# A change to a kernel

A Trainium2 kernel in raw Bass. Each change is traced through the code before it is run; then its result is given, and at the end why.

## The inputs

The reference program's inputs, by name, type and shape:

~~~text
x: float32 [64, 32, 128]
ctx_1024: float32 [64, 257, 128]
L0_xattn_Wv: float32 [128, 128]
L0_xattn_Wk: float32 [128, 128]
L0_xattn_Wq: float32 [128, 128]
L0_xattn_Wo: float32 [128, 128]
L0_xattn_bo: float32 [128]
L0_attn_W_dkv: float32 [128, 32]
L0_attn_W_uk: float32 [32, 512]
L0_attn_W_uv: float32 [32, 512]
L0_attn_W_dq: float32 [128, 64]
L0_attn_W_uq: float32 [64, 512]
L0_attn_W_qr: float32 [64, 256]
L0_attn_W_kr: float32 [128, 32]
L0_attn_W_out: float32 [512, 128]
L0_attn_idx_wq: float32 [128, 256]
L0_attn_idx_wk: float32 [128, 64]
L0_attn_idx_w: float32 [4]
L0_attn_raw_delta: float32 [16]
L0_ffn_w_router: float32 [8, 128]
L0_ffn_w_gate: float32 [8, 352, 128]
L0_ffn_w_up: float32 [8, 352, 128]
L0_ffn_w_down: float32 [8, 128, 352]
~~~

## The kernel

This version passes the check below. Parts that the changes do not touch are left out, as marked.

~~~python
import concourse.bass as bass
from concourse import mybir
from contextlib import ExitStack
import math
F32 = mybir.dt.float32
F32R = mybir.dt.float32r
I32 = mybir.dt.int32
ALU = mybir.AluOpType
ACT = mybir.ActivationFunctionType
AX = mybir.AxisListType
B, L, D = 64, 32, 128
S = 257
SP = 258
KC = 128
XH, XD = 16, 8
G = 4
T = B * L // 128
NH, DH, DR = 8, 64, 32
CKV, CQ = 32, 64
E, I = 8, 352
# ... lines 21 to 23 left out
TILES = (2 * B * L + E * 127) // 128
# ... lines 25 to 27 left out
def bc(ap, shape):
    return ap.broadcast_to(shape)
def f(ap):
# ... lines 31 to 37 stand in the diff
        def sb(name, shape, dt=F32, stack=held):
            return stack.enter_context(nc.sbuf_tensor(name, shape, dt))
        def sem(name):
            return held.enter_context(nc.semaphore(name))
        X = sb("X", [128, T, D])
        I128 = sb("I128", [128, 128])
        mean = sb("mean", [128, T])
        var = sb("var", [128, T])
        rstd = sb("rstd", [128, T])
# ... lines 47 to 55 stand in the diff
        BM = sb("BM", [128, 4])
        wrT = sb("wrT", [128, E])
        rank = sb("rank", [128, E])
        GW = sb("GW", [128, E * IP])
        UW = sb("UW", [128, E * IP])
        DW = sb("DW", [128, E * IC * D])
        RC = sb("RC", [128, routing.shape[1]])
        first = ExitStack()
        XL = sb("XL", [128, T, D], F32, first)
        XLT = sb("XLT", [128, T * 128], F32, first)
        CR = sb("CR", [128, 4, S], F32, first)
        KS = sb("KS", [128, 2, S], F32, first)
        V = sb("V", [KC, 4, 2, D], F32, first)
# ... lines 69 to 73 left out
        VLB = sb("VLB", [128, B, D], F32, first)
# ... lines 75 to 86 left out
        cpos, spos = sb("cpos", [128, 16], F32, first), sb("spos", [128, 16], F32, first)
        uqT = sb("uqT", [DH, NH, CQ], F32, first)
        ukT = sb("ukT", [DH, NH, CKV], F32, first)
        uvT = sb("uvT", [DH, NH, CKV], F32, first)
        woutS = PT[0:DH, :, :].rearrange("p a n -> p (a n)").rearrange("p (h d) -> p h d", h=NH)
        first.close()
# ... lines 93 to 117 stand in the diff
        xeT = sb("xeT", [128, T * 128])
        tk = sb("tk", [128, 6, T, E])
        tm = sb("tm", [128, 5, T])
# ... lines 121 to 126 left out
        before = sb("before", [128, E, E])
# ... lines 128 to 133 left out
        full, inner, tile_of, slot = (sb(n, [128, N2]) for n in ("full", "inner", "tile_of", "slot"))
        SA = sb("SA", [128, N2, 128])
        SE_ = sb("SE_", [128, N2, TILES])
        SV = sb("SV", [128, N2, 2, TILES])
# ... lines 138 to 146 left out
        PS = held.enter_context(nc.psum_tensor("PS", [128, 8, 512], F32))
        bank = [PS[:, i, :] for i in range(8)]
        in_x = [sem(f"in_x{n}") for n in range(4)]
        in_ident, in_sa, in_wqk, in_attn, in_moe, in_rot = (sem("in_" + n) for n in ("ident", "sa", "wqk", "attn", "moe", "rot"))
        in_ctx = [sem(f"in_ctx{j}") for j in range(4)]
        ln_step, std_ready, ln_out = sem("ln_step"), sem("std_ready"), sem("ln_out")
        x1_stats, x2_stats = sem("x1_stats"), sem("x2_stats")
# ... lines 154 to 158 left out
        absorbed, absorbed_out = sem("absorbed"), sem("absorbed_out")
        wqr_in = sem("wqr_in")
# ... lines 161 to 163 left out
        in_last, vl_proj, vl_copied, vl_stored, in_vl = (sem(n) for n in ("in_last", "vl_proj", "vl_copied", "vl_stored", "in_vl"))
        p_turned, pt_act, pt_dve, i_spread, r_turned, r_copied = (sem("p_turned"), sem("pt_act"), sem("pt_dve"),
            sem("i_spread"), sem("r_turned"), sem("r_copied"))
# ... lines 167 to 175 stand in the diff
            "gate_w", "up_w", "gate", "up", "silu", "hidden", "down", "ys", "summed", "out")}
        gathered = [sem(f"gathered{n}") for n in range(XRING)]
        scattered = [sem(f"scattered{n}") for n in range(YRING)]
        in_y = [sem(f"in_y{n}") for n in range(4)]
        stored = sem("stored")
        def owners_of(engine, own, s):
            _, got = nc.values_load_multi_w_load_instructions(offset[0:1, s:min(s + 4, TILES)], engines=[engine],
                                                              min_val=0, max_val=IP * (E - 1))
            own.extend(got)
        at = 0
        parts = {}
        for name, width in (("earlier", 128), ("ones", 128), ("tile_earlier", 128), ("per_expert", E), ("column", 128),
                            ("tile", TILES), ("spare", TILES), ("fills", T - 1), ("starts", T), ("row", N2), ("lower", E * E)):
# ... lines 189 to 198 stand in the diff
            def step(ins):
                ins.then_inc(ln_step, 1)
                done[0] += 1
                return done[0]
            half, dif, dev = lnt[:, 0, :], lnt[:, 1, :], lnt[:, 2, :]
            step(v.tensor_tensor(half, ST[:, :, 1], ST[:, :, 4], ALU.add))
# ... lines 205 to 220 left out
        def _(sp):
# ... lines 222 to 228 left out
            for dst, src in ((WqS, wq), (WkS, wk), (WvS, wv), (WoS, wo), (HM, head_mask)):
                sp.dma_start(dst[:, :], src).then_inc(in_wqk, 16)
            sp.dma_start(boB[:, :], bc(bo.unsqueeze(0), [128, D])).then_inc(in_wqk, 16)
            def load_ctx(k, j):
                if not isinstance(k, int) or k >= 4:
                    sp.wait_ge(v_proj, k - 3)
                sp.dma_start(CR[:, j, :], ctxT[:, bass.ds(k * S, S)]).then_inc(in_ctx[j], 16)
            for j in range(4):
                load_ctx(j, j)
# ... lines 238 to 245 stand in the diff
            for n in range(4):
                own = v_last[16 * n:16 * n + 16, :].unsqueeze(0)
                sp.dma_start(VLB[:, 16 * n:16 * n + 16, :], bc(own, [128, 16, D])).then_inc(in_vl, 16)
            for j in range(4):
                load_ctx(4 + j, j)
            sp.dma_start(GW[:, :], w_gate).then_inc(in_moe, 16)
            sp.dma_start(UW[:, :], w_up).then_inc(in_moe, 16)
            sp.dma_start(DW[:, :], w_down).then_inc(in_moe, 16)
# ... lines 254 to 274 left out
        def _(g):
# ... lines 276 to 281 left out
            def last_key(k, j):
# ... lines 283 to 285 left out
                own = VLB[:, bass.ds(k, 1), :].rearrange("p b (g d) -> p (b g) d", g=G)
                g.tensor_tensor(PL[:, j % 2, :, :], own, bc(PR[:, j % 2, :, S - 1:S], [128, G, L]), ALU.mult).then_inc(last_ready, 1)
            def spread_inverses(k, j):
# ... lines 289 to 291 left out
                shape = [128, G, 4, XD]
                g.tensor_tensor(RI[:, j % 2, :, :].rearrange("p g (h d) -> p g h d", d=XD), bc(BM[:, :].unsqueeze(1).unsqueeze(3), shape),
                                bc(rinv[:, :].unsqueeze(2).unsqueeze(3), shape), ALU.mult).then_inc(i_spread, 1)
            def sum_heads(k, j, unit):
# ... lines 296 to 302 left out
                g.tensor_tensor(OT[:, L * j:L * j + L], O2[:, 0, :], O2[:, 1, :], ALU.add).then_inc(o_summed, 1)
            def step(k, j, unit, last=False):
                last_key(k, j)
                spread_inverses(k, j)
                if not last:
# ... lines 308 to 315 stand in the diff
            g.wait_ge(ln_out, T)
            for n in range(4):
                s = slice(4 * n, 4 * n + 4)
                g.tensor_tensor(X[:, s, :], X[:, s, :], bc(boB[:, :].unsqueeze(1), [128, 4, D]), ALU.add).then_inc(x_biased, 1)
            g.wait_ge(q_scaled, 4)
            g.wait_ge(in_vl, 64)
            for k in range(4):
                step(k, k, 0)
            with g.Fori(1, T - 1) as i:
                for j in range(4):
                    step(4 * i + j, j, i)
# ... lines 327 to 349 stand in the diff
                g.tensor_tensor(SV[:, s, 1, :], SE_[:, s, :],
                                bc(WT[:, n, :].unsqueeze(2), [128, T, TILES]), ALU.mult).then_inc(c["weighed"], 1)
# ... lines 352 to 354 left out
            def gather(s):
                g.indirect_dma_start(XG[:, s % XRING, :], None, x_table[:, :],
                                     bass.IndirectOffsetOnAxis(IDX[:, s:s + 1], 0)).then_inc(gathered[s % XRING], 16)
# ... lines 358 to 369 left out
        def _(a):
# ... lines 371 to 401 left out
            def exps(k, j):
# ... lines 403 to 406 left out
                for gr in range(G):
                    a.wait_ge(max_ready, 4 * k + gr + 1)
                    src, bias = bank[gr][:, 0:S], nmax[:, gr:gr + 1]
# ... lines 410 to 415 left out
            def step(k, j, last=False):
                if not last or k + 1 < B:
                    exps(k + 1, j + 1)
                turned_copy(k)
                if not last or k + 3 < B:
                    k_copy(k + 3, j + 3)
                if not last or k + 2 < B:
                    v_copy(k + 2, (j + 2) % 4)
# ... lines 424 to 428 left out
            for k in range(4):
                step(k, k)
            with a.Fori(1, T - 1) as i:
                for j in range(4):
# ... lines 433 to 485 stand in the diff
                a.activation(xeT[:, 512 * n:512 * n + 512], bank[n][:, :], ACT.Copy).then_inc(c["xeT"], 1)
            for n in range(4):
                copied(n)
            a.wait_ge(c["pair"], 1)
            a.activation(WT[:, 0, :], tm[:, 4, :], ACT.Sigmoid, scale=-1.0).then_inc(c["w_out"], 1)
            a.activation(WT[:, 1, :], tm[:, 4, :], ACT.Sigmoid).then_inc(c["w_out"], 1)
            a.wait_ge(c["totals"], 1)
            a.activation(TOT[:, :], bank[6][:, 0:128], ACT.Copy).then_inc(c["tot_out"], 1)
# ... lines 494 to 503 left out
            own = []
# ... lines 505 to 520 left out
        def _(v):
# ... lines 522 to 581 left out
            def residual(unit):
                v.wait_ge(wo_done, unit + 1)
                xt = X[:, bass.ds(unit, 1), :].rearrange("p t d -> p (t d)")
# ... lines 585 to 587 left out
            def step(k, j, unit, last=False):
                invert_sums(k, j)
                if not last or k + 1 < B:
                    maxima(k + 1)
                if not isinstance(k, int) or k >= 1:
                    own_blocks(k - 1)
                if j == 1 and (not isinstance(unit, int) or unit >= 1):
                    residual(unit - 1)
                turned_copy(k)
# ... lines 597 to 604 left out
            with v.Fori(1, T - 1) as i:
                for j in range(4):
                    step(4 * i + j, j, i)
            for k in range(B - 4, B):
                step(k, k % 4, T - 1, True)
            own_blocks(B - 1)
# ... lines 611 to 710 stand in the diff
                v.tensor_scalar(xe[:, t, :], X[:, t, :], mean[:, t:t + 1], rstd[:, t:t + 1], ALU.subtract, ALU.mult).then_inc(c["xe"], 1)
            n = [0]
            def did(ins):
                n[0] += 1
                ins.then_inc(c["tk"], 1)
                return n[0]
            def small_step(ins):
                v.wait_ge(c["tk"], did(ins))
# ... lines 719 to 817 left out
        def _(t):
            t.wait_ge(in_ident, 16)
            def turn_x(n):
                for m in range(4):
                    t.wait_ge(ln_out, 4 * n + m + 1)
                    ins = t.transpose(bank[n][:, 128 * m:128 * m + 128], XL[:, 4 * n + m, :], I128[:, :])
# ... lines 824 to 831 left out
            for n in range(1, 4):
                turn_x(n)
# ... lines 834 to 840 stand in the diff
                t.wait_ge(v_copied, 2)
                for h in range(NH):
                    hp, r = h // 2, h % 2
                    ins = t.matmul(bank[6][32 * hp:32 * hp + 32, 128 * r:128 * r + 128], uvT[:, h, :], woutS[:, h, :], start=True, stop=True)
                ins.then_inc(absorbed, 1)
# ... lines 846 to 854 left out
            def project_values(k, j):
# ... lines 856 to 859 left out
                for ch in range(2):
                    ins = t.matmul(bank[6][:, D * ch:D * ch + D], CR[:, j, KC * ch:KC * ch + KC], WvS[:, :], start=True, stop=True)
                ins.then_inc(v_proj, 1)
            def score(k, j):
# ... lines 864 to 867 left out
                for gr in range(G):
                    rows = slice(32 * gr, 32 * gr + 32)
# ... lines 870 to 898 left out
            def step(k, j, unit, last=False):
                if not last or k + 1 < B:
                    score(k + 1, j + 1)
                if not isinstance(k, int) or k >= 1:
                    if last and j == 2:
                        t.wait_ge(x1_ready, unit)
                    weigh(k - 1, (j - 1) % 4)
                    if j == 1 and (not isinstance(unit, int) or unit >= 1):
                        project_out(unit - 1)
                    turn_inverses(k - 1, (j - 1) % 4)
                turn(k, j, 0)
                turn(k, j, 1)
                if not last or k + 2 < B:
                    project_values(k + 2, (j + 2) % 4)
                if not last or k + 3 < B:
                    project_keys(k + 3, j + 3, unit)
# ... lines 915 to 921 left out
            for k in range(4):
                if k == 0:
                    t.wait_ge(absorbed_out, 2)
                step(k, k, 0)
            with t.Fori(1, T - 1) as i:
                for j in range(4):
                    step(4 * i + j, j, i)
            for k in range(B - 4, B):
# ... lines 930 to 1011 stand in the diff
                    ins = t.matmul(bank[4][:, E * m:E * m + E], xeT[:, 128 * m:128 * m + 128], wrT[:, :], start=True, stop=True)
                ins.then_inc(c["logits"], 1)
            for n in range(4):
                for m in range(4):
                    t.wait_ge(c["xe"], 4 * n + m + 1)
                    ins = t.transpose(bank[n][:, 128 * m:128 * m + 128], xe[:, 4 * n + m, :], I128[:, :])
                ins.then_inc(c["turned"], 1)
# ... lines 1019 to 1028 left out
            for q in range(N2):
# ... lines 1030 to 1034 left out
                ins = t.matmul(bank[7][:, 128:128 + 2 * TILES], SA[:, q, :], SV[:, q, :, :].rearrange("p a s -> p (a s)"),
# ... lines 1036 to 1073 left out
def kernel(x, ctx_1024, L0_xattn_Wv, L0_xattn_Wk, L0_xattn_Wq, L0_xattn_Wo, L0_xattn_bo, L0_attn_W_dkv, L0_attn_W_uk,
# ... lines 1075 to 1086 left out
    rows = (np.arange(2)[None, :, None] * B * L + np.arange(T)[None, None, :] * 128 + p[:, None, None] - 2 * B * L).reshape(128, N2)
    routing = np.concatenate([
# ... lines 1089 to 1094 left out
        same(128 * np.arange(1, T)), same(128 * np.arange(T)), rows.astype(np.float32),
        same((np.arange(E)[None, :] < np.arange(E)[:, None]).astype(np.float32)),
    ], axis=1)
    arrays = {
        "x": a(x).reshape(B * L, D),
        "ctxT": a(ctx_1024).transpose(2, 0, 1).reshape(D, B * S),
# ... lines 1101 to 1107 stand in the diff
        "w_uvT": a(L0_attn_W_uv).reshape(CKV, NH, DH).transpose(2, 1, 0),
        "w_qr": a(L0_attn_W_qr).reshape(CQ, NH, DR),
        "w_out": a(L0_attn_W_out).reshape(NH, DH, D).transpose(1, 0, 2),
        "raw_delta": a(L0_attn_raw_delta),
# ... lines 1112 to 1125 left out
    aps = {n: nc.dram_tensor(n, v.shape, mybir.dt.from_np(v.dtype), kind="ExternalInput").ap() for n, v in arrays.items()}
    aps["out"] = nc.dram_tensor("out", (B * L, D), F32, kind="ExternalOutput").ap()
    aps["v_last"] = nc.dram_tensor("v_last", (B, D), F32, kind="Internal").ap()
    aps["x_table"] = nc.dram_tensor("x_table", (B * L, D), F32, kind="Internal").ap()
# ... lines 1130 to 1133 left out
~~~

## The check

Each version is built for the chip and then run in the instruction-level simulator with its race detector on. The run must end, and the outputs must be finite and agree with the reference within bounds. A version can fail by a data race, a semaphore race, a deadlock, NaN or inf, wrong values, a read of memory that it has not written, or a refusal by the build. The simulator fills memory that was never written with NaN and refuses most reads of bytes that still belong to an earlier tile.

## Change 1, to the kernel above

~~~diff
--- before.py
+++ after.py
@@ -31,7 +31,7 @@
     return ap.bitcast(F32)
 def counts(value):
     return not isinstance(value, int) or value > 0
-def build(nc, x, ctxT, ctx_last, v_last, wq, wk, wv, wo, bo, w_dq, w_kv, w_uqT, w_ukT, w_uvT, w_qr, w_out, raw_delta,
+def build(nc, x, ctxT, ctx_last, v_last, wq, wk, wv, wo, bo, w_dqT, w_kv, w_uqT, w_ukT, w_uvT, w_qr, w_out, raw_delta,
           w_router, w_gate, w_up, w_down, ident, head_mask, cos_pos, sin_pos, own_sequence, expert_rank, routing, x_table, y_table, out):
     held = ExitStack()
     with held:
@@ -47,9 +47,12 @@
         std = sb("std", [128, T])
         ST = sb("ST", [128, T, 6])
         lnt = sb("lnt", [128, 4, T])
-        WkvS = sb("WkvS", [128, CKV + DR])
-        WdqS = sb("WdqS", [128, CQ])
+        WdqT = sb("WdqT", [CQ, 128])
         WA = sb("WA", [CQ, NH, 2, 32])
+        WQK = sb("WQK", [128, 2, NH + 1, 32])
+        KB = sb("KB", [128, 2, 4, 2, 32])
+        CKB = sb("CKB", [128, 3, 2, 132])
+        shift = sb("shift", [128, T])
         Wvo = sb("Wvo", [128, 2, D])
         cosT = sb("cosT", [128, 16])
         sinT = sb("sinT", [128, 16])
@@ -93,25 +96,20 @@
         second = ExitStack()
         xl = sb("xl", [128, 2, 128], F32, second)
         xlT = sb("xlT", [128, 2, 128], F32, second)
-        cqT = sb("cqT", [CQ, 2, 128], F32, second)
-        RR = sb("RR", [128, 2, 9, 32], F32, second)
-        AB = sb("AB", [128, 2, 9, 32], F32, second)
-        EX = sb("EX", [128, 2, 9, 32], F32, second)
-        LG = sb("LG", [128, 2, 9, 32], F32, second)
-        SPL = sb("SPL", [128, 2, 9, 2, 16], F32, second)
-        MC = sb("MC", [128, 2, 9, 2, 16], F32, second)
-        MS = sb("MS", [128, 2, 9, 2, 16], F32, second)
-        TT = sb("TT", [128, 2, 10, 2, 32], F32, second)
-        XT = sb("XT", [128, 2, 5, 128], F32, second)
-        SS = sb("SS", [128, 2, 8, 32], F32, second)
-        SD = sb("SD", [128, 2, 8, 32], F32, second)
-        SE = sb("SE", [128, 2, 8, 32], F32, second)
-        SN = sb("SN", [128, 2, 8, 32], F32, second)
-        PTb = sb("PTb", [128, 2, 8, 32], F32, second)
-        CKB = sb("CKB", [128, 2, 4, 32], F32, second)
-        nm8 = sb("nm8", [128, 2, 8], F32, second)
-        s8 = sb("s8", [128, 2, 8], F32, second)
-        r8 = sb("r8", [128, 2, 8], F32, second)
+        AB = sb("AB", [128, 18, 32], F32, second)
+        EX = sb("EX", [128, 18, 32], F32, second)
+        LG = sb("LG", [128, 18, 32], F32, second)
+        SPL = sb("SPL", [128, 18, 2, 16], F32, second)
+        MC = sb("MC", [128, 18, 2, 16], F32, second)
+        MS = sb("MS", [128, 18, 2, 16], F32, second)
+        TT = sb("TT", [128, 2, 18, 2, 32], F32, second)
+        XT = sb("XT", [128, 2, 4, 4, 32], F32, second)
+        SD = sb("SD", [128, 16, 32], F32, second)
+        SE = sb("SE", [128, 2, 2, 128], F32, second)
+        PTb = sb("PTb", [128, 2, 2, 128], F32, second)
+        nm = sb("nm", [128, 16], F32, second)
+        inv = sb("inv", [128, 2, 2, 4], F32, second)
+        ON = sb("ON", [128, 2, 2, 4, 32], F32, second)
         OS = sb("OS", [128, 2, 2, 128], F32, second)
         second.close()
         xe = sb("xe", [128, T, 128])
@@ -167,9 +165,9 @@
         pv_done, o_masked, o_halved, o_summed, wo_done, x1_ready = (sem("pv_done"), sem("o_masked"), sem("o_halved"),
             sem("o_summed"), sem("wo_done"), sem("x1_ready"))
         b = {n: sem("b_" + n) for n in (
-            "xl", "turned", "xlT", "cqT", "kv", "q", "rr", "abs", "exp", "ln", "copied", "sp", "mc", "ms",
-            "rot", "dup", "T", "xt_a", "xt_v", "s", "ss", "max", "sub", "se", "sum", "inv", "norm", "pt", "pv",
-            "os", "o", "x2", "pe_ready", "kr", "ckv", "blocks")}
+            "zeroed", "shift", "xl", "turned", "xlT", "qkv", "abs", "exp", "ln", "copied", "blocks", "sp", "mc", "ms", "rot",
+            "T_first", "T_keys", "T_second", "xt_first", "keys", "xt_second", "s", "max", "sub", "se", "pt", "pt_out",
+            "pv", "inv", "on", "os", "o", "x2")}
         c = {n: sem("c_" + n) for n in (
             "xe", "turned", "xeT", "logits", "tk", "pair", "counted", "totals", "tot_out", "placed", "step", "steps",
             "owners", "chosen", "valued", "weighed", "listed", "ids", "w_out", "x_stored", "xg_turned", "xg_copied",
@@ -189,10 +187,9 @@
             parts[name] = RC[:, at:at + width]
             at += width
         PAIRS = T // 2
-        def first_of(i, s):
-            return 2 * i + s + 1
-        def second_of(i, s):
-            return 2 * i + s - 1
+        qkv = PS[:, 1:4, 0:384].rearrange("p b (c n) -> p b c n", c=2)
+        by_bank = lambda ap: ap.rearrange("p (b g) d -> p b (g d)", b=3)
+        weighted = PS[:, 6:8, 0:264].rearrange("p s (r n) -> p s r n", r=2)
         LN_STEPS = 8
         def finish_norm(v, n):
             done = [LN_STEPS * n]
@@ -238,8 +235,8 @@
             for dst, src in ((uqT[:, :, :], w_uqT), (ukT[:, :, :], w_ukT), (uvT[:, :, :], w_uvT), (woutS, w_out)):
                 sp.dma_start(dst, src).then_inc(in_attn, 16)
             sp.dma_start(WA[:, :, 1, :], w_qr).then_inc(wqr_in, 16)
-            sp.dma_start(WkvS[:, :], w_kv).then_inc(in_attn, 16)
-            sp.dma_start(WdqS[:, :], w_dq).then_inc(in_attn, 16)
+            sp.dma_start(WQK[:, :, NH, :], w_kv.rearrange("p (c d) -> p c d", c=2)).then_inc(wqr_in, 16)
+            sp.dma_start(WdqT[:, :], w_dqT).then_inc(wqr_in, 16)
             sp.wait_ge(vl_copied, 1)
             sp.dma_start(v_last, VL[:, :]).then_inc(vl_stored, 16)
             sp.wait_ge(vl_stored, 16)
@@ -308,8 +305,12 @@
                     mask_queries(k + 4, j)
                 if not isinstance(k, int) or k >= 1:
                     sum_heads(k - 1, (j - 1) % 4, unit - (j == 0))
+            g.memset(KB[:, :, :, :, :], 0.0).then_inc(b["zeroed"], 1)
             g.wait_ge(in_wqk, 96)
             g.wait_ge(in_rot, 64)
+            for n in range(3):
+                g.tensor_tensor(CKB[:, n, :, 128:132], bc(BM[:, :].unsqueeze(1), [128, 2, 4]),
+                                bc(BM[:, :].unsqueeze(1), [128, 2, 4]), ALU.mult).then_inc(b["zeroed"], 1)
             g.wait_ge(q_scaled, 1)
             for j in range(4):
                 mask_queries(j, j)
@@ -327,23 +328,16 @@
             for k in range(B - 4, B):
                 step(k, k % 4, T - 1, True)
             sum_heads(B - 1, 3, T - 1)
-            def first_stage(i):
-                for s in range(2):
-                    w = first_of(i, s)
-                    g.wait_ge(b["ckv"], w)
-                    if counts(w - 2):
-                        g.wait_ge(b["pv"], w - 2)
-                    g.tensor_tensor(CKB[:, s, :, :], bc(TT[:, s, 8, 0, :].unsqueeze(1), [128, 4, 32]),
-                                    bc(BM[:, :].unsqueeze(2), [128, 4, 32]), ALU.mult).then_inc(b["blocks"], 1)
-                for s in range(2):
-                    w = first_of(i, s)
-                    g.wait_ge(b["sp"], w)
-                    full = [128, 9, 2, 16]
-                    g.tensor_tensor(MS[:, s, :, :, :], SPL[:, s, :, :, :], bc(sinT[:, :].unsqueeze(1).unsqueeze(1), full), ALU.mult).then_inc(b["ms"], 1)
-            g.wait_ge(in_rot, 64)
-            first_stage(0)
-            with g.Fori(1, PAIRS) as i:
-                first_stage(i)
+            def blocks(n):
+                g.wait_ge(b["copied"], n + 1)
+                if n >= 3:
+                    g.wait_ge(b["pv"], n - 2)
+                shape = [128, 2, 4, 32]
+                own = TT[:, n % 2, :, 0, :].rearrange("p (s h) d -> p s h d", s=2)[:, :, NH, :]
+                g.tensor_tensor(CKB[:, n % 3, :, 0:128].rearrange("p s (j d) -> p s j d", j=4), bc(own.unsqueeze(2), shape),
+                                bc(BM[:, :].unsqueeze(1).unsqueeze(3), shape), ALU.mult).then_inc(b["blocks"], 1)
+            for n in range(PAIRS):
+                blocks(n)
             def value(n):
                 s = slice(n * N2 // 2, (n + 1) * N2 // 2)
                 g.tensor_tensor(SV[:, s, 0, :], SE_[:, s, :], bc(row_of[:, s].unsqueeze(2), [128, N2 // 2, TILES]), ALU.mult).then_inc(c["valued"], 1)
@@ -433,53 +427,85 @@
                     step(4 * i + j, j)
             for k in range(B - 4, B):
                 step(k, k % 4, True)
+            a.wait_ge(absorbed, 3)
+            a.activation(WQK[:, :, 0:NH, :].rearrange("p c h d -> p h c d"),
+                         bank[0][:, :].rearrange("p (h c d) -> p h c d", h=NH, c=2), ACT.Copy).then_inc(absorbed_out, 1)
             root(a, 1)
             a.add_instruction(mybir.InstLoadActFuncSet(name=nc.get_next_instruction_name(), act_func_set_id=6, ins=[], outs=[]))
-            def normed_turned(i):
+            a.wait_ge(b["shift"], 1)
+            a.wait_ge(b["zeroed"], 1)
+            def normed(n):
+                if n >= 1:
+                    a.wait_ge(b["turned"], n)
                 for s in range(2):
-                    a.wait_ge(b["turned"], first_of(i, s))
-                    a.activation(xlT[:, s, :], bank[s][:, 0:128], ACT.Copy).then_inc(b["xlT"], 1)
-            def softmax_exp(i):
-                for s in range(2):
-                    a.wait_ge(b["sub"], second_of(i, s))
-                    a.activation(SE[:, s, :, :], SD[:, s, :, :], ACT.Exp, scale=(DH + DR) ** -0.5).then_inc(b["se"], 1)
-            def softplus_exp(i):
-                for s in range(2):
-                    w = first_of(i, s)
-                    q = bank[2 + s][:, :].rearrange("p (h c d) -> p h c d", c=2, d=32)
-                    a.wait_ge(b["q"], w)
-                    a.activation(RR[:, s, 0:8, :], q[:, :, 1, :], ACT.Copy).then_inc(b["rr"], 1)
-                    a.wait_ge(b["rr"], w)
-                    a.wait_ge(b["kr"], w)
-                    a.activation(AB[:, s, :, :], RR[:, s, :, :], ACT.Abs).then_inc(b["abs"], 1)
-                    a.wait_ge(b["abs"], w)
-                    a.activation(EX[:, s, :, :], AB[:, s, :, :], ACT.Exp, scale=-1.0).then_inc(b["exp"], 1)
-            def softplus_log(i):
-                for s in range(2):
-                    w = first_of(i, s)
-                    a.wait_ge(b["exp"], w)
-                    a.activation(LG[:, s, :, :], EX[:, s, :, :], ACT.Ln, bias=1.0).then_inc(b["ln"], 1)
-                for s in range(2):
-                    q = bank[2 + s][:, :].rearrange("p (h c d) -> p h c d", c=2, d=32)
-                    a.activation(TT[:, s, 0:8, 0, :], q[:, :, 0, :], ACT.Copy).then_inc(b["copied"], 1)
-            def rotated(i):
-                for s in range(2):
-                    a.wait_ge(b["T"], first_of(i, s))
-                    a.activation(XT[:, s, 0:4, :].rearrange("p a n -> p (a n)"), bank[2 + s][:, :], ACT.Copy).then_inc(b["xt_a"], 1)
-            def step(i, before=True, after=True):
-                if before:
-                    softmax_exp(i)
-                softplus_exp(i)
-                if after:
-                    normed_turned(i + 1)
-                softplus_log(i)
-                rotated(i)
-            normed_turned(0)
-            step(0, before=False)
-            with a.Fori(1, PAIRS - 1) as i:
-                step(i)
-            step(PAIRS - 1, after=False)
-            softmax_exp(PAIRS)
+                    m = 2 * n + s
+                    ins = a.activation(xl[:, s, :], X[:, m, :], ACT.Identity, bias=shift[:, m:m + 1], scale=rstd[:, m:m + 1])
+                ins.then_inc(b["xl"], 1)
+            def normed_turned(n):
+                a.wait_ge(b["turned"], n + 1)
+                if n >= 1:
+                    a.wait_ge(b["qkv"], n)
+                a.activation(xlT[:, :, :].rearrange("p s n -> p (s n)"), bank[0][:, 0:256], ACT.Copy).then_inc(b["xlT"], 1)
+            def softplus_exp(n):
+                a.wait_ge(b["qkv"], n + 1)
+                a.activation(by_bank(AB[:, :, :]), qkv[:, :, 1, :], ACT.Abs).then_inc(b["abs"], 1)
+                a.wait_ge(b["abs"], n + 1)
+                a.activation(EX[:, :, :], AB[:, :, :], ACT.Exp, scale=-1.0).then_inc(b["exp"], 1)
+            def softplus_log(n):
+                a.wait_ge(b["exp"], n + 1)
+                if n >= 1:
+                    a.wait_ge(b["sp"], n)
+                a.activation(LG[:, :, :], EX[:, :, :], ACT.Ln, bias=1.0).then_inc(b["ln"], 1)
+            def latent_copy(n):
+                if n >= 2:
+                    a.wait_ge(b["T_second"], n - 1)
+                    a.wait_ge(b["blocks"], n - 1)
+                a.activation(TT[:, n % 2, :, 0, :].rearrange("p (b g) d -> p b g d", b=3),
+                             qkv[:, :, 0, :].rearrange("p b (g d) -> p b g d", g=6), ACT.Copy).then_inc(b["copied"], 1)
+            def turned_queries(n, s):
+                a.wait_ge(b["T_second" if s else "T_first"], n + 1)
+                if n >= 1:
+                    a.wait_ge(b["s"], n)
+                a.activation(XT[:, s, :, :, :].rearrange("p j n q -> p n j q"), bank[4][:, :].rearrange("p (n j q) -> p n j q", n=4, j=4),
+                             ACT.Copy).then_inc(b["xt_second" if s else "xt_first"], 1)
+            def turned_keys(n):
+                a.wait_ge(b["T_keys"], n + 1)
+                for r in range(2):
+                    rows = slice(64 * r, 64 * r + 64)
+                    own = KB[rows, :, :, r, :].rearrange("p s j k -> p (s j) k")
+                    ins = a.activation(own, bank[0][rows, 256:512].rearrange("p (m k) -> p m k", k=32), ACT.Copy)
+                ins.then_inc(b["keys"], 1)
+            def softmax_exp(n):
+                a.wait_ge(b["sub"], n + 1)
+                if n >= 1:
+                    a.wait_ge(b["pt"], n)
+                a.activation(SE[:, :, :, :].rearrange("p s r m -> p (s r m)"), SD[:, :, :].rearrange("p m k -> p (m k)"),
+                             ACT.Exp, scale=(DH + DR) ** -0.5).then_inc(b["se"], 1)
+            def probs_turned(n):
+                a.wait_ge(b["pt"], n + 1)
+                if n >= 1:
+                    a.wait_ge(b["pv"], n)
+                a.activation(PTb[:, :, :, :].rearrange("p s r q -> p (s r q)"), bank[5][:, :], ACT.Copy).then_inc(b["pt_out"], 1)
+            for n in range(-2, PAIRS + 2):
+                if 0 <= n - 2:
+                    probs_turned(n - 2)
+                if n + 2 < PAIRS:
+                    normed(n + 2)
+                if 0 <= n + 1 < PAIRS:
+                    softplus_exp(n + 1)
+                if 0 <= n < PAIRS:
+                    turned_queries(n, 0)
+                    turned_keys(n)
+                if 0 <= n + 1 < PAIRS:
+                    softplus_log(n + 1)
+                if 0 <= n < PAIRS:
+                    turned_queries(n, 1)
+                if 0 <= n + 1 < PAIRS:
+                    latent_copy(n + 1)
+                if 0 <= n - 1 < PAIRS:
+                    softmax_exp(n - 1)
+                if n + 2 < PAIRS:
+                    normed_turned(n + 2)
             root(a, 2)
             def copied(n):
                 a.wait_ge(c["turned"], n + 1)
@@ -611,100 +637,56 @@
             residual(T - 1)
             v.wait_ge(x1_stats, 2 * T)
             finish_norm(v, 1)
-            def normed_tiles(i):
+            v.scalar_tensor_tensor(out=shift[:, :], in0=mean[:, :], scalar=-1.0, in1=rstd[:, :], op0=ALU.mult, op1=ALU.mult).then_inc(b["shift"], 1)
+            def rotate(n):
+                v.wait_ge(b["ln"], n + 1)
+                v.scalar_tensor_tensor(out=SPL[:, :, :, :].rearrange("p (b g) a d -> p b (g a d)", b=3), in0=qkv[:, :, 1, :], scalar=0.0,
+                                       in1=by_bank(LG[:, :, :]), op0=ALU.max, op1=ALU.add).then_inc(b["sp"], 1)
+                v.wait_ge(b["sp"], n + 1)
+                halves = SPL[:, :, :, :].rearrange("p g a d -> p (g a) d")
+                full = [128, 36, 16]
+                v.tensor_tensor(MC[:, :, :, :].rearrange("p g a d -> p (g a) d"), halves, bc(cosT[:, :].unsqueeze(1), full), ALU.mult).then_inc(b["mc"], 1)
+                v.tensor_tensor(MS[:, :, :, :].rearrange("p g a d -> p (g a) d"), halves, bc(sinT[:, :].unsqueeze(1), full), ALU.mult).then_inc(b["ms"], 1)
+                v.wait_ge(b["mc"], n + 1)
+                v.wait_ge(b["ms"], n + 1)
+                if n >= 2:
+                    v.wait_ge(b["T_second"], n - 1)
+                v.tensor_tensor(TT[:, n % 2, :, 1, 0:16], MC[:, :, 0, :], MS[:, :, 1, :], ALU.subtract).then_inc(b["rot"], 1)
+                v.tensor_tensor(TT[:, n % 2, :, 1, 16:32], MS[:, :, 0, :], MC[:, :, 1, :], ALU.add).then_inc(b["rot"], 1)
+            def normalise(n):
+                v.wait_ge(b["pv"], n + 1)
+                v.reciprocal(inv[:, :, :, :], weighted[:, :, :, 128:132]).then_inc(b["inv"], 1)
+                v.wait_ge(b["inv"], n + 1)
+                v.tensor_tensor(ON[:, :, :, :, :], weighted[:, :, :, 0:128].rearrange("p s r (j d) -> p s r j d", j=4),
+                                bc(inv[:, :, :, :].unsqueeze(4), [128, 2, 2, 4, 32]), ALU.mult).then_inc(b["on"], 1)
+                v.wait_ge(b["on"], n + 1)
+                if n >= 1:
+                    v.wait_ge(b["o"], n)
+                v.transpose(OS[:, :, :, :].rearrange("p s r n -> p (s r n)"), ON[:, :, :, :, :].rearrange("p s r j d -> p (s r j d)")).then_inc(b["os"], 1)
+            def centred_scores(n):
+                v.wait_ge(b["s"], n + 1)
+                sc = bank[5][:, :].rearrange("p (m k) -> p m k", k=32)
+                v.tensor_reduce(nm[:, :], sc, AX.X, ALU.max).then_inc(b["max"], 1)
+                v.wait_ge(b["max"], n + 1)
+                if n >= 1:
+                    v.wait_ge(b["se"], n)
+                v.tensor_tensor(SD[:, :, :], sc, bc(nm[:, :].unsqueeze(2), [128, 16, 32]), ALU.subtract).then_inc(b["sub"], 1)
+            def residual2(n):
+                v.wait_ge(b["o"], n + 1)
+                own = X[:, 2 * n:2 * n + 2, :]
+                v.tensor_tensor(own, PS[:, 6:8, 264:392], own, ALU.add).then_inc(b["x2"], 1)
+                v.wait_ge(b["x2"], n + 1)
                 for s in range(2):
-                    t = 2 * i + s
-                    v.tensor_scalar(xl[:, s, :], X[:, bass.ds(t, 1), :].rearrange("p t d -> p (t d)"),
-                                    mean[:, bass.ds(t, 1)], rstd[:, bass.ds(t, 1)], ALU.subtract, ALU.mult).then_inc(b["xl"], 1)
-            def centred_scores(i):
-                for s in range(2):
-                    w = second_of(i, s)
-                    v.wait_ge(b["s"], w)
-                    for r in range(2):
-                        v.transpose(SS[:, s, 4 * r:4 * r + 4, :].rearrange("p h k -> p (h k)"), bank[4 + 2 * r + s][:, 0:128]).then_inc(b["ss"], 1)
-                    v.wait_ge(b["ss"], 2 * w)
-                    v.tensor_reduce(nm8[:, s, :], SS[:, s, :, :], AX.X, ALU.max).then_inc(b["max"], 1)
-                    v.wait_ge(b["max"], w)
-                    v.tensor_tensor(SD[:, s, :, :], SS[:, s, :, :], bc(nm8[:, s, :].unsqueeze(2), [128, 8, 32]), ALU.subtract).then_inc(b["sub"], 1)
-            def compressed(i):
-                for s in range(2):
-                    v.wait_ge(b["kv"], first_of(i, s))
-                    v.tensor_copy(cqT[:, s, :], bank[s][0:CQ, 128:256]).then_inc(b["cqT"], 1)
-            def keys_and_values(i):
-                for s in range(2):
-                    v.tensor_copy(RR[:, s, 8, :], bank[s][:, 256 + CKV:256 + CKV + DR]).then_inc(b["kr"], 1)
-                    v.tensor_copy(TT[:, s, 8:10, 0, :], bc(bank[s][:, 256:256 + CKV].unsqueeze(1), [128, 2, 32])).then_inc(b["ckv"], 1)
-            def probabilities(i):
-                for s in range(2):
-                    w = second_of(i, s)
-                    v.wait_ge(b["se"], w)
-                    v.tensor_reduce(s8[:, s, :], SE[:, s, :, :], AX.X, ALU.add).then_inc(b["sum"], 1)
-                    v.wait_ge(b["sum"], w)
-                    v.reciprocal(r8[:, s, :], s8[:, s, :]).then_inc(b["inv"], 1)
-                    v.wait_ge(b["inv"], w)
-                    v.tensor_tensor(SN[:, s, :, :], SE[:, s, :, :], bc(r8[:, s, :].unsqueeze(2), [128, 8, 32]), ALU.mult).then_inc(b["norm"], 1)
-                    v.wait_ge(b["norm"], w)
-                    v.transpose(PTb[:, s, :, :].rearrange("p h k -> p (h k)"), SN[:, s, :, :].rearrange("p h k -> p (h k)")).then_inc(b["pt"], 1)
-            def weighted_turned(i):
-                for s in range(2):
-                    v.wait_ge(b["pv"], second_of(i, s))
-                    v.transpose(OS[:, s, :, :].rearrange("p r n -> p (r n)"), bank[4 + s][:, 256:512]).then_inc(b["os"], 1)
-            def rotate(i):
-                for s in range(2):
-                    w = first_of(i, s)
-                    v.wait_ge(b["ln"], w)
-                    v.scalar_tensor_tensor(out=SPL[:, s, :, :, :].rearrange("p h a d -> p h (a d)"), in0=RR[:, s, :, :], scalar=0.0,
-                                           in1=LG[:, s, :, :], op0=ALU.max, op1=ALU.add).then_inc(b["sp"], 1)
-                for s in range(2):
-                    v.wait_ge(b["sp"], first_of(i, s))
-                    full = [128, 9, 2, 16]
-                    v.tensor_tensor(MC[:, s, :, :, :], SPL[:, s, :, :, :], bc(cosT[:, :].unsqueeze(1).unsqueeze(1), full), ALU.mult).then_inc(b["mc"], 1)
-                for s in range(2):
-                    w = first_of(i, s)
-                    v.wait_ge(b["mc"], w)
-                    v.wait_ge(b["ms"], w)
-                    v.tensor_tensor(TT[:, s, 0:9, 1, 0:16], MC[:, s, :, 0, :], MS[:, s, :, 1, :], ALU.subtract).then_inc(b["rot"], 1)
-                    v.tensor_tensor(TT[:, s, 0:9, 1, 16:32], MS[:, s, :, 0, :], MC[:, s, :, 1, :], ALU.add).then_inc(b["rot"], 1)
-                    v.wait_ge(b["rot"], 2 * w)
-                    v.tensor_copy(TT[:, s, 9, 1, :], TT[:, s, 8, 1, :]).then_inc(b["dup"], 1)
-            def residual2(i):
-                for s in range(2):
-                    v.wait_ge(b["o"], second_of(i, s))
-                    xt = X[:, bass.ds(2 * i + s - 2, 1), :].rearrange("p t d -> p (t d)")
-                    v.tensor_tensor(xt, bank[6 + s][:, 128:256], xt, ALU.add).then_inc(b["x2"], 1)
-                for s in range(2):
-                    v.wait_ge(b["x2"], second_of(i, s))
-                    xt = X[:, bass.ds(2 * i + s - 2, 1), :].rearrange("p t d -> p (t d)")
-                    v.bn_stats(ST[:, bass.ds(2 * i + s - 2, 1), :].rearrange("p t s -> p (t s)"), xt).then_inc(x2_stats, 1)
-            def rotated_keys(i):
-                for s in range(2):
-                    v.wait_ge(b["T"], first_of(i, s))
-                    v.tensor_copy(XT[:, s, 4, :], bank[4 + s][:, 128:256]).then_inc(b["xt_v"], 1)
-            def step(i, before=True, after=True):
-                keys_and_values(i)
-                if after:
-                    normed_tiles(i + 1)
-                if before:
-                    centred_scores(i)
-                    probabilities(i)
-                if before:
-                    weighted_turned(i)
-                rotate(i)
-                if after:
-                    compressed(i + 1)
-                if before:
-                    residual2(i)
-                rotated_keys(i)
-            normed_tiles(0)
-            compressed(0)
-            step(0, before=False)
-            with v.Fori(1, PAIRS - 1) as i:
-                step(i)
-            step(PAIRS - 1, after=False)
-            centred_scores(PAIRS)
-            probabilities(PAIRS)
-            weighted_turned(PAIRS)
-            residual2(PAIRS)
+                    v.bn_stats(ST[:, 2 * n + s, :], X[:, 2 * n + s, :]).then_inc(x2_stats, 1)
+            for n in range(PAIRS + 2):
+                if n < PAIRS:
+                    rotate(n)
+                if 0 <= n - 2:
+                    normalise(n - 2)
+                if 0 <= n - 1 < PAIRS:
+                    centred_scores(n - 1)
+                if 0 <= n - 2:
+                    residual2(n - 2)
             v.wait_ge(x2_stats, T)
             finish_norm(v, 2)
             for t in range(T):
@@ -834,7 +816,7 @@
                 project_queries(n - 1)
             project_queries(3)
             def absorb():
-                t.wait_ge(in_attn, 16 * 6)
+                t.wait_ge(in_attn, 16 * 4)
                 for h in range(NH):
                     ins = t.matmul(bank[5][0:CQ, 32 * h:32 * h + 32], uqT[:, h, :], ukT[:, h, :], start=True, stop=True)
                 ins.then_inc(absorbed, 1)
@@ -930,82 +912,100 @@
                 step(k, k % 4, T - 1, True)
             weigh(B - 1, 3)
             turn_inverses(B - 1, 3)
+            t.wait_ge(wqr_in, 48)
+            t.wait_ge(absorbed_out, 2)
+            t.matmul(bank[0][:, :], WdqT[:, :], WA[:, :, :, :].rearrange("p h c d -> p (h c d)"), start=True, stop=True).then_inc(absorbed, 1)
             project_out(T - 1)
-            t.wait_ge(wqr_in, 16)
             t.wait_ge(x1_ready, T)
-            def turn_normed(i):
+            t.wait_ge(absorbed_out, 3)
+            def turn_normed(n):
+                t.wait_ge(b["xl"], n + 1)
+                if n >= 2:
+                    t.wait_ge(b["keys"], n - 1)
                 for s in range(2):
-                    t.wait_ge(b["xl"], first_of(i, s))
-                    t.transpose(bank[s][:, 0:128], xl[:, s, :], I128[:, :]).then_inc(b["turned"], 1)
-            def latent_scores(i):
+                    ins = t.transpose(bank[0][:, 128 * s:128 * s + 128], xl[:, s, :], I128[:, :])
+                ins.then_inc(b["turned"], 1)
+            def queries_and_keys(n):
+                t.wait_ge(b["xlT"], n + 1)
+                if n >= 1:
+                    t.wait_ge(b["sp"], n)
+                    t.wait_ge(b["copied"], n)
+                for s, first, last, bk, col in ((0, 0, 6, 1, 0), (0, 6, 9, 2, 0), (1, 0, 3, 2, 96), (1, 3, 9, 3, 0)):
+                    ins = t.matmul(qkv[:, bk - 1, :, col:col + 32 * (last - first)], xlT[:, s, :],
+                                   WQK[:, :, first:last, :].rearrange("p c h d -> p c (h d)"), start=True, stop=True)
+                ins.then_inc(b["qkv"], 1)
+            def turn_queries(n, s):
+                if s == 0:
+                    t.wait_ge(b["rot"], 2 * n + 2)
+                    t.wait_ge(b["copied"], n + 1)
+                    if n >= 1:
+                        t.wait_ge(b["xt_second"], n)
+                else:
+                    t.wait_ge(b["xt_first"], n + 1)
+                for m in range(4):
+                    src = TT[:, n % 2, 9 * s + 2 * m:9 * s + 2 * m + 2, :, :].rearrange("p h c d -> p (h c d)")
+                    ins = t.transpose(bank[4][:, 128 * m:128 * m + 128], src, I128[:, :])
+                ins.then_inc(b["T_second" if s else "T_first"], 1)
+            def turn_keys(n):
+                if n + 1 < PAIRS:
+                    t.wait_ge(b["xlT"], n + 2)
                 for s in range(2):
-                    w = second_of(i, s)
-                    t.wait_ge(b["xt_a"], w)
-                    t.wait_ge(b["xt_v"], w)
-                    t.sem_inc(b["pe_ready"], 1)
+                    src = TT[:, n % 2, 9 * s + NH, :, :].rearrange("p c d -> p (c d)")
+                    for r in range(2):
+                        ins = t.matmul(bank[0][64 * r:64 * r + 64, 256 + 128 * s:384 + 128 * s], src, I128[:, :], start=True, stop=True)
+                ins.then_inc(b["T_keys"], 1)
+            def latent_scores(n):
+                t.wait_ge(b["xt_second"], n + 1)
+                t.wait_ge(b["keys"], n + 1)
+                if n >= 1:
+                    t.wait_ge(b["pt_out"], n)
+                for s in range(2):
                     for j in range(4):
-                        for r in range(2):
-                            rows, q = slice(64 * r, 64 * r + 64), slice(32 * j, 32 * j + 32)
-                            ins = t.matmul(bank[4 + 2 * r + s][32 * j:32 * j + 32, 0:128],
-                                           XT[rows, s, 4, q], XT[rows, s, 0:4, q], start=True, stop=True)
-                    ins.then_inc(b["s"], 1)
-            def compress(i):
+                        dst = bank[5][:, 256 * s:256 * s + 256].rearrange("p (r m) -> p r m", r=2)[:, :, 32 * j:32 * j + 32]
+                        ins = t.matmul(dst, XT[:, s, j, :, :].rearrange("p n q -> p (n q)"),
+                                       KB[:, s, j, :, :].rearrange("p r k -> p (r k)"), start=True, stop=True)
+                ins.then_inc(b["s"], 1)
+            def turn_probs(n):
+                t.wait_ge(b["se"], n + 1)
                 for s in range(2):
-                    t.wait_ge(b["xlT"], first_of(i, s))
-                    t.matmul(bank[s][0:CQ, 128:256], WdqS[:, :], xlT[:, s, :], start=True, stop=True)
-                    t.matmul(bank[s][:, 256:256 + CKV + DR], xlT[:, s, :], WkvS[:, :], start=True, stop=True).then_inc(b["kv"], 1)
-            def queries(i):
+                    for r in range(2):
+                        ins = t.transpose(bank[5][:, 256 * s + 128 * r:256 * s + 128 * r + 128], SE[:, s, r, :], I128[:, :])
+                ins.then_inc(b["pt"], 1)
+            def weigh_compressed(n):
+                t.wait_ge(b["pt_out"], n + 1)
+                t.wait_ge(b["blocks"], n + 1)
+                if n >= 1:
+                    t.wait_ge(b["x2"], n)
                 for s in range(2):
-                    t.wait_ge(b["cqT"], first_of(i, s))
-                    t.matmul(bank[2 + s][:, :], cqT[:, s, :], WA[:, :, :, :].rearrange("p h c d -> p (h c d)"),
-                             start=True, stop=True).then_inc(b["q"], 1)
-            def weigh_compressed(i):
+                    for r in range(2):
+                        ins = t.matmul(bank[6 + s][:, 132 * r:132 * r + 132], PTb[:, s, r, :], CKB[:, n % 3, s, :], start=True, stop=True)
+                ins.then_inc(b["pv"], 1)
+            def latent_out(n):
+                t.wait_ge(b["os"], n + 1)
                 for s in range(2):
-                    t.wait_ge(b["blocks"], second_of(i, s))
-                    t.wait_ge(b["pt"], second_of(i, s))
                     for r in range(2):
-                        probs = PTb[:, s, 4 * r:4 * r + 4, :].rearrange("p h q -> p (h q)")
-                        ins = t.matmul(bank[4 + s][:, 256 + 128 * r:384 + 128 * r], probs,
-                                       CKB[:, s, :, :].rearrange("p j d -> p (j d)"), start=True, stop=True)
-                    ins.then_inc(b["pv"], 1)
-            def latent_out(i):
-                for s in range(2):
-                    t.wait_ge(b["os"], second_of(i, s))
-                    for r in range(2):
-                        ins = t.matmul(bank[6 + s][:, 128:256], OS[:, s, r, :], Wvo[:, r, :], start=(r == 0), stop=(r == 1))
-                    ins.then_inc(b["o"], 1)
-            def turn_rotated(i):
-                for s in range(2):
-                    t.wait_ge(b["dup"], first_of(i, s))
-                    t.wait_ge(b["copied"], first_of(i, s))
-                    for n in range(5):
-                        src = TT[:, s, 2 * n:2 * n + 2, :, :].rearrange("p h c d -> p (h c d)")
-                        dst = bank[2 + s][:, 128 * n:128 * n + 128] if n < 4 else bank[4 + s][:, 128:256]
-                        ins = t.transpose(dst, src, I128[:, :])
-                    ins.then_inc(b["T"], 1)
-            def step(i, before=True, after=True):
-                if before:
-                    latent_scores(i)
-                if after:
-                    turn_normed(i + 1)
-                queries(i)
-                if before:
-                    weigh_compressed(i)
-                if after:
-                    compress(i + 1)
-                if before:
-                    latent_out(i)
-                turn_rotated(i)
-            turn_normed(0)
-            compress(0)
-            step(0, before=False)
-            with t.Fori(1, PAIRS - 1) as i:
-                step(i)
-            step(PAIRS - 1, after=False)
-            latent_scores(PAIRS)
-            weigh_compressed(PAIRS)
-            latent_out(PAIRS)
-            t.wait_ge(b["x2"], T)
+                        ins = t.matmul(bank[6 + s][:, 264:392], OS[:, s, r, :], Wvo[:, r, :], start=(r == 0), stop=(r == 1))
+                ins.then_inc(b["o"], 1)
+            t.wait_ge(b["zeroed"], 4)
+            for n in range(-2, PAIRS + 2):
+                if 0 <= n - 2:
+                    weigh_compressed(n - 2)
+                if 0 <= n + 1 < PAIRS:
+                    queries_and_keys(n + 1)
+                if 0 <= n - 1 < PAIRS:
+                    latent_scores(n - 1)
+                if 0 <= n < PAIRS:
+                    turn_queries(n, 0)
+                    turn_keys(n)
+                if 0 <= n - 2:
+                    latent_out(n - 2)
+                if 0 <= n < PAIRS:
+                    turn_queries(n, 1)
+                if n + 2 < PAIRS:
+                    turn_normed(n + 2)
+                if 0 <= n - 1 < PAIRS:
+                    turn_probs(n - 1)
+            t.wait_ge(b["x2"], PAIRS)
             def route(n):
                 t.wait_ge(c["xeT"], n + 1)
                 for m in range(4 * n, 4 * n + 4):
@@ -1101,7 +1101,7 @@
         "ctx_last": a(ctx_1024)[:, S - 1, :].T,
         "wq": a(L0_xattn_Wq).T, "wk": a(L0_xattn_Wk).T, "wv": a(L0_xattn_Wv).T, "wo": a(L0_xattn_Wo).T,
         "bo": a(L0_xattn_bo),
-        "w_dq": a(L0_attn_W_dq),
+        "w_dqT": a(L0_attn_W_dq).T,
         "w_kv": np.concatenate([a(L0_attn_W_dkv), a(L0_attn_W_kr)], axis=1),
         "w_uqT": a(L0_attn_W_uq).reshape(CQ, NH, DH).transpose(2, 1, 0),
         "w_ukT": a(L0_attn_W_uk).reshape(CKV, NH, DH).transpose(2, 1, 0),
~~~

### Trace

1. Hunks in order.
- Signature and host arrays: `w_dq` becomes `w_dqT`, shape [CQ,128].
- Held SBUF: `WkvS`, `WdqS` go. New are `WdqT`, `WQK` [128,2,9,32], `KB` [128,2,4,2,32], `CKB` [128,3,2,132], `shift`.
- Second stack: reshaped to 18 groups, with new `nm`, `inv`, `ON`.
- Semaphore set `b` is renamed. Views: `qkv` = banks 1-3 columns 0:384, `weighted` = banks 6-7 columns 0:264.
- SP: two DMAs move from `in_attn` to `wqr_in`.
- GpSimd: memset of `KB`, three writes of `CKB[..,128:132]`, `blocks`.
- ScalarE, VectorE, TensorE: the latent attention is rewritten as unrolled loops, PAIRS = 8.
- `absorb` waits for `in_attn` 64. A new matmul goes into bank 0.

2. DMA counts. `in_attn` has four DMAs, 64, matching `16 * 4`. `wqr_in` has three, 48, matching `t.wait_ge(wqr_in, 48)`. Both are full counts.

3. Early GpSimd writes. `KB` and `CKB` are held and allocated before `first` is opened, so they overlap no stack. The `CKB` writes read `BM` after `g.wait_ge(in_rot, 64)`; the DMA of `BM` is left out. `zeroed` counts 1 for the memset and 4 in total. ScalarE waits for 1 before writing `KB`, TensorE for 4. All increments come from one engine.

4. New bank 0 matmul: `WdqT` [64,128] against `WA` [64,512] gives [128,512], one bank. It follows `wqr_in` 48 and `absorbed_out` 2. Who last read bank 0? `exps` reads `bank[gr][:, 0:S]`; `turn(63)` on TensorE presumably waits on those, and its lines are left out. The bodies of `turn_inverses` and `weigh` are left out too, so their banks are not visible. ScalarE copies after `absorbed` 3 (two increments in `absorb`, one here), and TensorE waits `absorbed_out` 3 before `turn_normed(0)` overwrites bank 0. The copy writes `WQK[:, :, 0:8]` and the DMA writes index 8, disjoint.

5. Second-stack first writes over first-stack bytes. ScalarE writes `xl` after `shift` 1, which follows `x1_stats` 2T and so every residual. Later writers descend from that, including GpSimd's read of `TT`.

6. Deadlock, by rounds. TensorE n=-2: `turn_normed(0)` needs `xl` 1, given by ScalarE `normed(0)`. ScalarE `normed_turned(0)` gives `xlT` 1. n=-1: `queries_and_keys(0)`; ScalarE `normed(1)` needs `turned` 1, then Abs, Exp, Ln, `latent_copy(0)`; `normed_turned(1)` needs `turned` 2, `qkv` 1. n=0: TensorE `queries_and_keys(1)` needs `xlT` 2, `sp` 1, `copied` 1, all available. `turn_queries(0,0)` needs `rot` 2 from `rotate(0)`. `turn_keys(0)` needs `xlT` 2. ScalarE: `softplus_exp(1)`, `turned_queries(0,0)`, `turned_keys(0)`; TensorE `turn_queries(0,1)`, `turn_normed(2)` needs `keys` 1.
Middle, n=4. TensorE `weigh_compressed(2)` needs `pt_out` 3 (ScalarE's first act of round 4, needing `pt` 3 from round 3 and `pv` 2), `blocks` 3, `x2` 2 (VectorE round 3). `latent_scores(3)` needs `pt_out` 3. `latent_out(2)` needs `os` 3: VectorE runs `rotate(4)` (`ln` 5 from ScalarE round 3, `T_second` 3), then `normalise(2)` (`pv` 3). `turn_probs(3)` needs `se` 4, after `centred_scores(3)`, which needs `s` 4. ScalarE `latent_copy(5)` needs `blocks` 4: `blocks(3)` needs `copied` 4, `pv` 1. `turned_queries(4,0)` needs `s` 4, issued earlier in TensorE's round. No cycle.
Last, n=9: `probs_turned(7)`, `weigh_compressed(7)`, `normalise(7)`, `latent_out(7)`, `residual2(7)`; `x2` ends at 8, `x2_stats` at 16.

7. Banks 1-3. After `qkv` n+1, ScalarE reads them in Abs and in `latent_copy(n)`; VectorE reads `qkv[:, :, 1, :]` in `rotate(n)` after `ln` n+1. Can the two engines read together? Abs precedes Ln, so it is ordered. `latent_copy(n)` is issued after `softplus_log(n)` and waits only on `T_second` and `blocks` at n-1, from older pairs; for n=0 it has no wait. VectorE starts on `ln` n+1 at the moment ScalarE begins `latent_copy(0)` straight after the Ln. The Trainium skill, "PSUM — Partial Sum Buffer", states that a ScalarE read with a VectorE read on one bank and quadrant collides, disjoint columns included. Here columns 0:192 (ScalarE) and 192:384 (VectorE) of banks 1-3, all 128 partitions, have no semaphore between them. `sp` n is awaited in `softplus_log(n)`, which covers only the previous pair. This is an unordered same-bank pair on every schedule.

8. Does the passing code hold such a pair? There, banks 2+s were read by ScalarE only, with VectorE working from the SBUF copy `RR`. Bank s had ScalarE reading 0:128 before `xlT`, then `kv`, then VectorE. The old code kept the engines apart; the direct VectorE read of the query bank is new.

9. Banks 6-7. `weigh_compressed(n)` waits `x2` n; `latent_out(n)` waits `os` n+1, which follows `on`; `residual2` waits `o`. All ordered. The group at 264:392 has start on r=0 and nothing interleaved.

10. Bank 0. `turn_keys(n)` waits `xlT` n+2, the last read of 0:256. `turn_normed(n+2)` waits `keys` n+1. For n=7 `xlT` 8 was awaited in `queries_and_keys(7)`. Closed. Bank 4 alternates through `xt_first` and `xt_second`.

11. Bank 5. `latent_scores(n)` waits `pt_out` n; `turn_probs(n)` waits `se`, after `sub`. The score output is strided [128,2,32], 64 columns, matching the moving 64. Each `start=True` clears bits only, and nothing accumulates.

12. Same-engine SBUF reuse. `AB` rewritten by Abs(n+1): `qkv` n+2 follows `sp` n+1, after Ln and Exp. `MC`/`MS` rewritten in `rotate(n+1)` against the `rot` reads of pair n: `ln` n+2 follows `qkv` n+2, which follows `sp` n+1 only, and `rot` 2n+2 is awaited by TensorE after `queries_and_keys(n+1)`. In ScalarE round n, `softplus_log(n+1)` comes after `turned_queries(n,0)` waits `T_first` n+1, which follows `rot` 2n+2, so this is ordered. `KB` rewrites follow the `s` n wait in `turned_queries(n,0)`. `inv` and `nm` are covered via `pv` and `s` chains.

13. Legality. Each VectorE op has one PSUM input. `normalise` uses four free dims. `weighted[..,128:132]` sums rely on `BM` being 0/1. GpSimd touches no PSUM.

14. Weighing. Counts and ordering close, apart from step 7: ScalarE's `latent_copy(0)` and VectorE's first op of `rotate(0)` read banks 1-3 with nothing between them, certain from pair 0. The unseen readers of bank 0 in step 4 add a possible earlier race of the same class. The forecast is a data race as a PSUM bank conflict; it would pass only if the detector ignores read against read.

Verdict before the run: it fails with a data race (chance of passing: 30 in 100).

### Result

The version failed with a data race.

~~~text
PsumBankConflict: PSUM bank conflict (core 0): DVE READ(PS) and the earlier Activation READ(PS) both use PSUM bank 1, partitions 0-31, and nothing orders them: the earlier instruction is Activation instruction #472 and engine DVE is only synchronized with Activation instructions through #471.
Prior Instruction I-1158 : ACT Activation out=[dt.float32@TT_set:[[2304, 128], [64, 18], [1, 32]]] in=[dt.float32@PS_set+512:[[4096, 128], [512, 3], [1, 192]], 0, 1, 0] func=ActivationFunctionType.Copy  update:S[b_copied]++1
Current Instruction I-2680 : DVE TensorScalarPtr wait:S[b_ln]>=1 out=[dt.float32@SPL_set:[[576, 128], [1, 576]]] in=[dt.float32@PS_set+704:[[4096, 128], [512, 3], [1, 192]], 0, dt.float32@LG_set:[[576, 128], [1, 576]]] op0=AluOpType.max reverse0=False op1=AluOpType.add reverse1=False apply_transpose=False is_tensor_scalar_addr=False is_scalar_tensor_tensor=True is_tensor_tensor_scan=False negate_second_output=False  update:S[b_sp]++1
~~~

## Trying a fix

Step 7 found this fault. I-1158, Activation #472, is `latent_copy(0)` reading columns 0:192 of banks 1-3; I-2680 is the first read in `rotate(0)`, columns 192:384. Its `b_ln` wait reaches #471, the Ln. `rotate(n)` must also await `copied` n+1.

~~~diff
--- before.py
+++ after.py
@@ -641,4 +641,5 @@
             def rotate(n):
                 v.wait_ge(b["ln"], n + 1)
+                v.wait_ge(b["copied"], n + 1)
                 v.scalar_tensor_tensor(out=SPL[:, :, :, :].rearrange("p (b g) a d -> p b (g a d)", b=3), in0=qkv[:, :, 1, :], scalar=0.0,
                                        in1=by_bank(LG[:, :, :]), op0=ALU.max, op1=ALU.add).then_inc(b["sp"], 1)
~~~

The wait puts the VectorE read after `latent_copy(n)` for every pair, and `queries_and_keys` already keeps the next write behind `sp` and `copied`. No cycle appears: `latent_copy(n)` is issued in ScalarE's round n-1 and needs VectorE only up to its round n-1, before `rotate(n)`. The remaining risk is a second fault in the rewritten rounds or in their left-out neighbours, which the early stop hid; banks 0 and 4 to 7 recount clean in the printed lines. Chance of passing: 82 in 100.

The patched version passed the check.

The run confirms that `b["copied"]` n+1 orders `rotate(n)` after `latent_copy(n)` and that no second fault shows in the simulator; the patched version was not run on a chip. The patch cures the fault. It gives up the overlap of the two reads, which the bank rule forbids. It also makes `rotate` inherit the copy's waits and, from n=1 on, puts it behind `turned_queries(n - 1, 1)`, which ScalarE issues between the Ln and the copy. Issuing `latent_copy` before `softplus_log` is another place to mend, not run.

## Why change 1 failed

The rule that decides the case is in the Trainium skill, "PSUM — Partial Sum Buffer": two engines may not touch one bank and quadrant at once, read against read and disjoint columns included. That page reports `PSUM_COLLISION`, status 1004 and wrong read data, so a chip would be harmed when the reads overlap (not run). Before the change VectorE took these values from the SBUF tile `RR`.

The trace in hindsight. The forecast was right: step 7 decided it, with the exact pair, banks and columns, and step 14 ranked it first. Step 7's "for n=0 it has no wait" is true but incomplete, since `if n >= 2` leaves `latent_copy` without a wait for n=1 as well. The result settles step 14's doubt: the detector does report read against read. Steps 3 and 4 rested on left-out lines (the DMA of `BM`, the last readers of bank 0, "presumably waits"); the patched version leaves those lines as they are and passes, so the simulator reported no earlier race on bank 0.

To carry over. When a change lets ScalarE and VectorE both read matmul output straight from PSUM, list every access per bank and quadrant rather than per column, and check that each pair from two engines is ordered, in either direction. Where one engine waits on a semaphore for this, the count must be reached only once the other engine's read has ended: it may be raised by that read or by something ordered after it, not by an earlier instruction alone.
